# A change to a kernel

A Trainium2 kernel in raw Bass. Each change is traced through the code before it is run; then its result is given, and at the end why.

## The inputs

From the reference program:

~~~python
kernel_name = 'mk_prb_d1_jaxref_r8_989fe9'
_drawn_inputs = setup_inputs
def setup_inputs(seed: int=0):
    np.random.seed(seed)
    _w = jnp.asarray
    def _L0_attn_setup():
        import jax, jax.numpy as jnp
        import numpy as np
        H = 16
        TOPK_RATIO = 0.05
        LN_EPS = 1e-05
        def _layernorm(t, gamma, beta):
            mu = t.mean(-1, keepdims=True)
            var = t.var(-1, keepdims=True)
            return (t - mu) * jax.lax.rsqrt(var + LN_EPS) * gamma + beta
        key = jax.random.key(seed)
        ks = jax.random.split(key, 4)
        B, N, C = (2, 256, 128)
        x = jax.random.normal(ks[0], (B, N, C), dtype=jnp.float32)
        Wqkv = jax.random.normal(ks[1], (3 * C, C), dtype=jnp.float32) * (1.0 / np.sqrt(C))
        Wproj = jax.random.normal(ks[2], (C, C), dtype=jnp.float32) * (1.0 / np.sqrt(C))
        return {'x': x, 'Wqkv': Wqkv, 'bqkv': jnp.zeros((3 * C,), jnp.float32), 'q_gamma': jnp.ones((C // H,), jnp.float32), 'q_beta': jnp.zeros((C // H,), jnp.float32), 'k_gamma': jnp.ones((C // H,), jnp.float32), 'k_beta': jnp.zeros((C // H,), jnp.float32), 'alpha': jnp.full((H,), 0.5, jnp.float32), 'Wproj': Wproj, 'bproj': jnp.zeros((C,), jnp.float32)}
    _L0_attn_in = _L0_attn_setup()
    def _L0_ffn_setup():
        import jax, jax.numpy as jnp
        import numpy as np
        NUM_OPS, B, T, D = (8, 8, 64, 128)
        key = jax.random.key(seed)
        k1, k2, k3, k4 = jax.random.split(key, 4)
        x = jax.random.normal(k1, (B, T, D), dtype=jnp.float32)
        W = jax.random.normal(k2, (NUM_OPS, D, D), dtype=jnp.float32) * 0.02
        b = jnp.zeros((NUM_OPS, D), dtype=jnp.float32)
        logits = 0.001 * jax.random.normal(k3, (NUM_OPS,), dtype=jnp.float32)
        u = jax.random.uniform(k4, (NUM_OPS,), dtype=jnp.float32, minval=1e-06, maxval=1.0 - 1e-06)
        return {'x': x, 'W': W, 'b': b, 'logits': logits, 'u': u}
    _L0_ffn_in = _L0_ffn_setup()
    _d = {'L0_attn_x': _L0_attn_in['x'], 'L0_attn_Wqkv': _L0_attn_in['Wqkv'], 'L0_attn_bqkv': _L0_attn_in['bqkv'], 'L0_attn_q_gamma': _L0_attn_in['q_gamma'], 'L0_attn_q_beta': _L0_attn_in['q_beta'], 'L0_attn_k_gamma': _L0_attn_in['k_gamma'], 'L0_attn_k_beta': _L0_attn_in['k_beta'], 'L0_attn_alpha': _L0_attn_in['alpha'], 'L0_attn_Wproj': _L0_attn_in['Wproj'], 'L0_attn_bproj': _L0_attn_in['bproj'], 'L0_ffn_W': _L0_ffn_in['W'], 'L0_ffn_b': _L0_ffn_in['b'], 'L0_ffn_logits': _L0_ffn_in['logits'], 'L0_ffn_u': _L0_ffn_in['u']}
    _x0 = _d['L0_attn_x']
    _d['L0_attn_x'] = jax.random.normal(jax.random.fold_in(jax.random.key(seed), 1), (32, 256, 128), dtype=_x0.dtype)
    del _x0
    return _d
def setup_inputs(seed=0):
    import zlib
    import numpy as np
    out = dict(_drawn_inputs(seed))
    spreads = {'L0_attn_bqkv': (0.0, 0.1),
     'L0_attn_q_gamma': (1.0, 0.2),
     'L0_attn_q_beta': (0.0, 0.1),
     'L0_attn_k_gamma': (1.0, 0.2),
     'L0_attn_k_beta': (0.0, 0.8),
     'L0_attn_alpha': (0.5, 0.6),
     'L0_attn_bproj': (0.0, 0.1),
     'L0_ffn_b': (0.0, 0.1)}
    factors = {}
    for name, (base, spread) in spreads.items():
        noise = np.random.default_rng([zlib.crc32(name.encode()), seed]).standard_normal(out[name].shape)
        drawn = base * np.exp(spread * noise) if base else spread * noise
        out[name] = jnp.asarray(drawn.astype(out[name].dtype))
    for name, factor in factors.items():
        out[name] = (out[name] * factor).astype(out[name].dtype)
    return out
~~~

## The kernel

This version passes the check below. Parts that the changes do not touch are left out, as marked.

~~~python
from contextlib import ExitStack
import numpy as np
import concourse.bass as bass
from concourse import mybir
F32 = mybir.dt.float32
BF16 = mybir.dt.bfloat16
ALU = mybir.AluOpType
ACT = mybir.ActivationFunctionType
AX_X = mybir.AxisListType.X
P = 128
H = 16
D = 8
C = H * D
N = 256
NT = N // P
TOPK = max(1, int(N * 0.05))
LN_EPS = 1e-5
SUM_EPS = 1e-8
SHARE_MIN = 1e-20
Z_EPS = 1e-6
SIDE_SCALE = float(np.float32(D) ** -0.25)
UNITS = H // 2
TILES = 4
QUADS = H // 4
VW = 32
VA = D + 1
REMOVED = -1.0
HUGE = float(2 ** 40)
PARTS = 3
SLOTS = [(0, 0), (0, 1), (0, 2), (1, 0), (1, 1), (1, 2), (2, 0), (2, 1)]
SLOTS_OF = ((slice(0, 3), slice(3, 6), slice(6, 8)), (slice(0, 8, 3), slice(1, 8, 3), slice(2, 8, 3)))
ROWS = len(SLOTS) * D
POOL_TILES = (3, 2, 4, 3, 4, 3, 3, 2)
POOL_SUM = sum(POOL_TILES)
POOL_UPTO = tuple(sum(POOL_TILES[:v]) for v in range(UNITS + 1))
RING = 8
FIRST = 4
XRING = 4
STEPS = 5
GROUPS = 2 * NT * H
def wait(engine, semaphore, value):
    if isinstance(value, int) and value <= 0:
        return None
    return engine.wait_ge(semaphore, value)
def wait_alone(engine, semaphore, value, passed):
    w = wait(engine, semaphore, value)
    if w is not None:
        w.then_inc(passed, 1)
def build(nc, x, Wqkv, bqkv, q_gamma, q_beta, k_gamma, k_beta, alpha, Wproj, bproj, W, bW, logits, u, y):
    B = x.shape[0]
    OPS = W.shape[0]
    assert x.shape[1:] == (N, C) and 2 * ROWS == P
    for side in range(2):
        for p in range(PARTS):
            assert [parts[side] for parts in SLOTS[SLOTS_OF[side][p]]] == [p] * sum(parts[side] == p for parts in SLOTS)
    scratch = nc.dram_tensor("part_slots", (2, H * ROWS, N), BF16, kind="Internal").ap()
    x_t = x.rearrange("b (t p) c -> b p t c", p=P)
    y_t = y.rearrange("b (t p) c -> b p t c", p=P)
    def exists(batch):
        return not isinstance(batch, int) or 0 <= batch < B
    with ExitStack() as ctx:
        def sb(name, shape, dt=F32):
            return ctx.enter_context(nc.sbuf_tensor(name, shape, dt))
        def ps(name, shape, dt=F32):
            return ctx.enter_context(nc.psum_tensor(name, shape, dt))
        def sem(name):
            return ctx.enter_context(nc.semaphore(name))
        ident = sb("ident", [P, P])
        minus_huge = sb("minus_huge", [P, P], BF16)
        minus_one = sb("minus_one", [P, P], BF16)
        gather = sb("gather", [P, P])
        eps_ident = sb("eps_ident", [P, P])
        own_head = sb("own_head", [P, H, VA])
        ones_row = sb("ones_row", [1, P])
        eps_row = sb("eps_row", [1, H, VA])
        w_in = sb("w_in", [P, 4, P])
        w_qk = sb("w_qk", [P, 2 * C])
        w_v = sb("w_v", [P, C])
        w_proj = sb("w_proj", [P, C])
        w_mean = sb("w_mean", [P, 2 * H])
# ... lines 81 to 98 left out
        x_sb = sb("x_sb", [P, 2, NT, C])
# ... lines 100 to 102 left out
        rsqrt = sb("rsqrt", [P, 4, GROUPS + NT])
        x_shift = sb("x_shift", [P, 2, NT])
        xn = sb("xn", [P, NT, C])
# ... lines 106 to 122 left out
        v_aug = sb("v_aug", [P, 2, NT, H, VW])
# ... lines 124 to 130 left out
        sums_rec, lin_rec, k_rec = (over_rec[:, i * NT * H:(i + 1) * NT * H] for i in range(3))
        lin = sb("lin", [P, 2, NT, C])
        x_res = sb("x_res", [P, NT, C])
        top = sb("top", [P, 2, TILES, 9])
        drop = sb("drop", [P, 2, TILES, 9])
        e8 = sb("e8", [P, 2, TILES, 8])
        next8 = sb("next8", [P, RING, TILES, 8])
        rest = sb("rest", [P, TILES, N])
        e = sb("e", [P, RING, TILES, N])
        below = sb("below", [P, RING, TILES, N], BF16)
        kept = sb("kept", [P, 4, 2, NT, N])
        z = sb("z", [P, 2, NT, H])
        oT = sb("oT", [P, 2, QUADS, N])
        o_sparse = sb("o_sparse", [P, NT, C])
        osT = sb("osT", [P, N])
        out_sb = sb("out_sb", [P, NT, C])
        score_ps = ps("score_ps", [P, 2, 2, NT, N])
        turn_ps = ps("turn_ps", [P, 2, NT, N])
        pv_ps = ps("pv_ps", [P, 512])
        work_ps = ps("work_ps", [P, 512])
        names = """wqk_loaded wvp_loaded bq_loaded gb_loaded gate_loaded ops_loaded even_x_loaded odd_x_loaded res_loaded y_stored
            pool_const pool_step gather_ready ident_ready setup_p setup_q gate_step
            wqk_copied w_vpT wvp_copied wqk_ready bqk_ready gb_ready gate_diff gate_logs mix_ready wv_ready bv_ready head_ready bout_ready
            scores_ready top_ready rest_ready next_ready drop_ready e8_ready waits_passed
            exp_done below_pool below_act turn_ready turn_copied pv_ready pv_copied
            x_stats x_mean rsqrt_step rsqrt_ready newton xn_ready
            w_xT xT_copied w_qk_ready sq_ready sq_step raw_ready ss_ready
            n_step qkn_ready w_qkT w_rest part_ready slots_written first_loaded slots_loaded
            dmax_ready dsub_ready dexp_ready ksum_step ksum_ready over_logs over_ready feat_ready
            w_v_ready v_copied w_kv kv_ready w_qfT qfT_copied w_lin lin_copied lin_ready
            w_turn sums_copied eps_ready osp_ready w_osT osT_copied w_out y_ready""".split()
        s = {n: sem(n) for n in names}
        x_loaded = (s["even_x_loaded"], s["odd_x_loaded"])
        block = ctx.enter_context(nc.Block())
        def iterations(engine, body):
            for it in range(-2, B + 2):
                body(it, it % 2, it % XRING)
        @block.sync
        def _(sp):
            sp.dma_start(x_sb[:, 0], x_t[0]).then_inc(x_loaded[0], 16)
            sp.dma_start(b_row[:, :], bqkv.partition_broadcast(PARTS)).then_inc(s["bq_loaded"], 16)
            sp.dma_start(mix[:, 0, :], alpha.partition_broadcast(P)).then_inc(s["gate_loaded"], 16)
# ... lines 173 to 175 left out
            sp.dma_start(w_in[:, 3, :], Wproj).then_inc(s["wvp_loaded"], 16)
            sp.dma_start(x_sb[:, 1], x_t[1]).then_inc(x_loaded[1], 16)
            for i, (g_in, b_in) in enumerate(((q_gamma, q_beta), (k_gamma, k_beta))):
                sp.dma_start(gamma_in[:, i, :], g_in.partition_broadcast(P)).then_inc(s["gb_loaded"], 16)
# ... lines 180 to 183 left out
            def store(it):
                if exists(it - 2):
                    wait_alone(sp, s["y_ready"], it - 1, s["waits_passed"])
                    sp.dma_start(y_t[it - 2], out_sb[:]).then_inc(s["y_stored"], 16)
            def body(it, par, xr):
# ... lines 189 to 195 left out
                if exists(it + 1):
# ... lines 197 to 208 left out
                    for units, loaded in ((slice(0, FIRST), "first_loaded"), (slice(FIRST, UNITS), "slots_loaded")):
                        for side, dst in enumerate((q_slots, k_slots)):
                            sp.dma_start(dst[:, nxt, units],
                                         scratch[side].rearrange("(g p) n -> p g n", p=P)[:, units]).then_inc(
                                             s[loaded], 16)
                store(it)
# ... lines 215 to 217 left out
        def _(pool):
            def select(out, op, fill, base_, pattern, mult, n):
                pool.wait_ge(s["pool_step"], n)
                return nc.gpsimd.affine_select(out=out, in_=out, compare_op=op, fill=fill, base=base_,
                                               pattern=pattern, channel_multiplier=mult)
            nc.gpsimd.memset(ident[:], 0.0).then_inc(s["pool_step"], 1)
            select(ident[:], ALU.not_equal, 1.0, 0, [[-1, P]], 1, 1).then_inc(s["ident_ready"], 1)
            nc.gpsimd.memset(minus_huge[:], 0.0).then_inc(s["pool_step"], 1)
            nc.gpsimd.memset(own_head[:], 1.0).then_inc(s["pool_step"], 1)
            nc.gpsimd.memset(ones_row[:], 1.0).then_inc(s["pool_const"], 1)
            nc.gpsimd.memset(ones3[:], 1.0).then_inc(s["gather_ready"], 1)
            nc.gpsimd.memset(v_aug[:], 0.0).then_inc(s["pool_step"], 1)
            select(minus_huge[:], ALU.not_equal, -HUGE, 0, [[-1, P]], 1, 4).then_inc(s["pool_const"], 1)
            select(own_head[:], ALU.is_ge, 0.0, 0, [[-D, H], [0, VA]], 1, 4).then_inc(s["pool_step"], 1)
            select(own_head[:], ALU.is_ge, 0.0, D - 1, [[D, H], [0, VA]], -1, 5).then_inc(s["pool_const"], 1)
            for par in range(2):
                nc.gpsimd.memset(v_aug[:, par, :, :, D:VA], 1.0).then_inc(s["pool_const"], 1)
            nc.gpsimd.memset(top[:], 0.0).then_inc(s["pool_const"], 1)
            nc.gpsimd.memset(eps_row[:], 0.0).then_inc(s["pool_step"], 1)
            pool.wait_ge(s["pool_step"], 6)
            nc.gpsimd.memset(eps_row[:, :, D:VA], Z_EPS).then_inc(s["pool_const"], 1)
            nc.gpsimd.memset(gather[:], 0.0).then_inc(s["pool_step"], 1)
            nc.gpsimd.memset(minus_one[:], 0.0).then_inc(s["pool_step"], 1)
            used = gather[:, 0:4 * VA].rearrange("p (j e) -> p j e", e=VA)
            spare = gather[:, 4 * VA:].rearrange("p (j e) -> p j e", e=VW - VA)
            select(used, ALU.not_equal, 1.0, 0, [[-VW, 4], [-1, VA]], 1, 7).then_inc(s["gather_ready"], 1)
            select(spare, ALU.not_equal, 1.0, -VA, [[-VW, 4], [-1, VW - VA]], 1, 7).then_inc(s["gather_ready"], 1)
            select(minus_one[:], ALU.not_equal, -1.0, 0, [[-1, P]], 1, 8).then_inc(s["gather_ready"], 1)
            pool.wait_ge(s["pool_const"], 7)
            gb = gamma[:].rearrange("p a h d -> p (a h d)")
            bb = beta[:].rearrange("p a h d -> p (a h d)")
            def halves(ap):
                return ap.rearrange("p (t f) -> p t f", t=NT)
            def heads(ap):
                return ap.rearrange("p (g d) -> p g d", d=D)
            def spread(ap):
                return ap.unsqueeze(2).to_broadcast([P, NT * 2 * H, D])
            def refine(it):
                lo = 0 if exists(it + 1) else GROUPS
                hi = GROUPS + NT if exists(it + 2) else GROUPS
                n = STEPS * (it + 2)
                v, r, half, out = (rsqrt[:, i, lo:hi] for i in range(4))
                pool.wait_ge(s["rsqrt_ready"], 2 * (it + 3))
                nc.gpsimd.tensor_tensor(half, half, v, ALU.mult).then_inc(s["newton"], 1)
                wait_alone(pool, s["newton"], n + 1, s["waits_passed"])
                nc.gpsimd.tensor_scalar(half, half, -1.0, 1.5, ALU.mult, ALU.add).then_inc(s["newton"], 1)
                pool.wait_ge(s["newton"], n + 2)
                nc.gpsimd.tensor_tensor(out, r, half, ALU.mult).then_inc(s["newton"], 1)
            def shift(it):
                n = STEPS * (it + 2)
                pool.wait_ge(s["newton"], n + 3)
                nc.gpsimd.tensor_tensor(x_shift[:, 0], moments[:, GROUPS:, 0], rsqrt[:, 3, GROUPS:],
                                        ALU.mult).then_inc(s["newton"], 1)
                wait_alone(pool, s["newton"], n + 4, s["waits_passed"])
                nc.gpsimd.tensor_scalar(x_shift[:, 1], x_shift[:, 0], -1.0, None, ALU.mult).then_inc(s["newton"], 1)
            def normalise(it, n):
                if n == 0:
                    pool.wait_ge(s["raw_ready"], it + 2)
                    pool.wait_ge(s["newton"], STEPS * (it + 2) + 3)
                    nc.gpsimd.tensor_tensor(heads(qk_a[:]), heads(qk_raw[:]), spread(rsqrt[:, 3, 0:GROUPS]),
                                            ALU.mult).then_inc(s["n_step"], 1)
                else:
                    pool.wait_ge(s["n_step"], 2 * (it + 1) + n)
                    dst, src, other, op, done = (
                        (qk_b, qk_a, gb, ALU.mult, "n_step"), (qkn, qk_b, bb, ALU.add, "qkn_ready"))[n - 1]
                    nc.gpsimd.tensor_tensor(halves(dst[:]), halves(src[:]),
                                            other.unsqueeze(1).to_broadcast([P, NT, 2 * C]),
                                            op).then_inc(s[done], 1)
            step = [0]
            def setup(ins):
                step[0] += 1
                ins.then_inc(s["setup_q"], 1)
                pool.wait_ge(s["setup_q"], step[0])
            def stage_shares():
# ... lines 292 to 316 left out
                nc.gpsimd.tensor_tensor(v4, v4, mix[:, 3, :].unsqueeze(2).to_broadcast([P, H, D]),
                                        ALU.mult).then_inc(s["wv_ready"], 1)
                nc.gpsimd.tensor_scalar(eps_ident[:], ident[:], SUM_EPS, None, ALU.mult).then_inc(s["eps_ready"], 1)
            def body(it, par, xr):
                nxt = 1 - par
                for u_ in range(UNITS):
# ... lines 323 to 325 left out
                    if exists(it):
                        q = u_ % 2
                        wait(pool, s["e8_ready"], g - 1)
                        wait_alone(pool, s["top_ready"], TILES * (g + 1), s["waits_passed"])
                        nc.gpsimd.tensor_tensor(drop[:, q], top[:, q], top[:, q, :, 1:2].to_broadcast(
                            [P, TILES, 9]), ALU.subtract).then_inc(s["drop_ready"], 1)
                    if u_ == 0 and it >= 0 and exists(it + 1):
                        pool.wait_ge(s["sq_ready"], it + 2)
                        src = qk_sq[:].rearrange("p (g d) -> p g d", d=D)
                        for i, (dst, w) in enumerate(((sq_half[:], 4), (sq_quarter[:], 2),
                                                      (moments[:, 0:GROUPS, 1:2], 1))):
                            if i:
                                pool.wait_ge(s["sq_step"], 2 * it + i)
                            nc.gpsimd.tensor_tensor(dst, src[:, :, 0:w], src[:, :, w:2 * w], ALU.add).then_inc(
                                s["sq_step" if i < 2 else "ss_ready"], 1)
                            src = dst
                    if u_ == 2 and it >= 0 and exists(it + 1):
                        normalise(it, 1)
                    if u_ == 3 and it >= 0 and exists(it + 1):
                        normalise(it, 2)
                    if exists(it if u_ >= 2 else it - 1):
                        r = (u_ - 2) % RING
                        for t in range(POOL_TILES[r]):
                            wait_alone(pool, s["next_ready"], TILES * (g - 2) + t + 1, s["waits_passed"])
                            nc.gpsimd.tensor_scalar(below[:, r, t, :], e[:, r, t, :],
                                                    next8[:, r, t, TOPK - 9:TOPK - 8], None,
                                                    ALU.is_lt).then_inc(s["below_pool"], 1)
                    if u_ == 1 and it >= 0 and (exists(it + 1) or exists(it + 2)):
                        refine(it)
                    if u_ == 1 and it >= 0 and exists(it + 1):
                        normalise(it, 0)
                    if u_ == 3 and it >= 0 and exists(it + 1):
                        pool.wait_ge(s["dmax_ready"], it + 2)
                        nc.gpsimd.tensor_tensor(heads(d_sub[:]), heads(qkn[:]), spread(d_max[:]),
                                                ALU.subtract).then_inc(s["dsub_ready"], 1)
                    if u_ == 4 and it >= -1 and exists(it + 2):
                        shift(it)
                    if u_ == 0 and exists(it - 1):
                        pool.wait_ge(s["over_ready"], it + 1)
                        nc.gpsimd.tensor_tensor(lin[:, nxt].rearrange("p t (h d) -> p (t h) d", d=D),
                                                lin_raw[:, :, 0:D],
                                                lin_rec.unsqueeze(2).to_broadcast([P, NT * H, D]),
                                                ALU.mult).then_inc(s["lin_ready"], 1)
                    if u_ == 5 and exists(it + 1):
                        pool.wait_ge(s["dexp_ready"], it + 2)
                        src = qk_exp[:, nxt, :, 1, :].rearrange("p t (h d) -> p t h d", d=D)
                        for i, (dst, w) in enumerate(((k_half[:], 4), (k_quarter[:], 2),
                                                      (k_sum.unsqueeze(2), 1))):
                            if i:
                                pool.wait_ge(s["ksum_step"], 2 * (it + 1) + i)
                            dst = dst.rearrange("p (t h) w -> p t h w", t=NT)
                            nc.gpsimd.tensor_tensor(dst, src[:, :, :, 0:w], src[:, :, :, w:2 * w], ALU.add).then_inc(
                                s["ksum_step" if i < 2 else "ksum_ready"], 1)
                            src = dst
                    if u_ == 7 and exists(it + 1):
                        pool.wait_ge(s["over_ready"], it + 2)
                        pool.wait_ge(s["dexp_ready"], it + 2)
                        nc.gpsimd.tensor_tensor(k_feat[:].rearrange("p t (h d) -> p t h d", d=D),
                                                qk_exp[:, nxt, :, 1, :].rearrange("p t (h d) -> p t h d", d=D),
                                                k_rec.rearrange("p (t h) -> p t h", t=NT).unsqueeze(3).to_broadcast(
                                                    [P, NT, H, D]), ALU.mult).then_inc(s["feat_ready"], 1)
                    if u_ == 7 and exists(it - 1):
                        pool.wait_ge(s["over_ready"], it + 2)
                        nc.gpsimd.tensor_tensor(o_sparse[:].rearrange("p t (h d) -> p (t h) d", d=D),
                                                sums_sb[:, :, 0:D],
# ... lines 391 to 396 left out
            def setup(ins):
                step[0] += 1
                ins.then_inc(s["setup_p"], 1)
                dve.wait_ge(s["setup_p"], step[0])
# ... lines 401 to 413 left out
            def newton(cols, n):
                v, r, half, out = (rsqrt[:, i, cols] for i in range(4))
                dve.wait_ge(s["rsqrt_ready"], 2 * (n // STEPS + 1))
                nc.vector.tensor_tensor(half, half, v, ALU.mult).then_inc(s["newton"], 1)
                alone(s["newton"], n + 1)
                nc.vector.tensor_scalar(half, half, -1.0, 1.5, ALU.mult, ALU.add).then_inc(s["newton"], 1)
                dve.wait_ge(s["newton"], n + 2)
                nc.vector.tensor_tensor(out, r, half, ALU.mult).then_inc(s["newton"], 1)
# ... lines 422 to 455 left out
            def stage_squares():
                dve.wait_ge(s["sq_ready"], 1)
                nc.vector.tensor_reduce(moments[:, 0:GROUPS, 1], qk_sq[:].rearrange("p (g d) -> p g d", d=D), AX_X, ALU.add).then_inc(
                    s["ss_ready"], 1)
            def stage_normalise():
                newton(slice(0, GROUPS + NT), STEPS)
                def heads(ap):
                    return ap.rearrange("p (g d) -> p g d", d=D)
                def halves(ap):
                    return ap.rearrange("p (t f) -> p t f", t=NT)
                def spread(ap):
                    return ap.unsqueeze(2).to_broadcast([P, NT * 2 * H, D])
# ... lines 468 to 495 left out
            def stage_select():
                dve.wait_ge(s["ops_loaded"], 16 * 3)
                for dst, src, n in ((w_sel, w_ops, P), (b_sel, b_ops, PARTS)):
                    setup(nc.vector.tensor_tensor(src[:], src[:], gate[0:n, 8, :].unsqueeze(2).to_broadcast([n, OPS, C]),
                                                  ALU.mult))
                    setup(nc.vector.tensor_tensor(src[:, 0:4], src[:, 0:4], src[:, 4:8], ALU.add))
                    setup(nc.vector.tensor_tensor(src[:, 0:2], src[:, 0:2], src[:, 2:4], ALU.add))
                    setup(nc.vector.tensor_tensor(dst[:], src[:, 0], src[:, 1], ALU.add))
            def stage_out_bias():
                setup(nc.vector.tensor_tensor(b_out[:], b_out[:], b_sel[:], ALU.add))
                in_parts(b_out[:], slice(3 * C, 4 * C)).then_inc(s["bout_ready"], 1)
            def alone(semaphore, value):
                wait_alone(dve, semaphore, value, s["waits_passed"])
            def body(it, par, xr):
                nxt = 1 - par
                def largest(g, q, t):
                    alone(s["scores_ready"], g + 1)
                    nc.vector.max(top[:, q, t, 1:9], score_ps[:, q, t // 2, t % 2, :]).then_inc(s["top_ready"], 1)
                def remove(u_, t):
                    g1 = it * UNITS + u_ - 1
                    wait(dve, s["next_ready"], TILES * (g1 - 1) + t + 1)
                    alone(s["e8_ready"], g1 + 1)
                    nc.vector.match_replace(rest[:, t, :], e8[:, (u_ - 1) % 2, t, :], e[:, (u_ - 1) % RING, t, :],
                                            REMOVED).then_inc(s["rest_ready"], 1)
                def following(u_, t):
                    alone(s["rest_ready"], TILES * (it * UNITS + u_ - 1) + t + 1)
                    nc.vector.max(next8[:, (u_ - 1) % RING, t, :], rest[:, t, :]).then_inc(s["next_ready"], 1)
# ... lines 523 to 584 left out
        def _(act):
# ... lines 586 to 591 left out
            def stage_gate():
                act.wait_ge(s["gate_diff"], 1)
                act.wait_ge(s["gate_loaded"], 16 * 3)
                nc.scalar.activation(gate[:, 9, :], gate[:, 3, :], ACT.Exp,
                                     accum_out=gate[:, 5, 0:1]).then_inc(s["gate_step"], 1)
                nc.scalar.activation(gate[:, 10, :], gate[:, 1, :], ACT.Ln).then_inc(s["gate_step"], 1)
                nc.scalar.activation(mix[:, 1, :], mix[:, 0, :], ACT.Exp, scale=-1.0).then_inc(s["gate_logs"], 1)
                act.wait_ge(s["gate_step"], 2)
                nc.scalar.activation(gate[:, 5, 1:2], gate[:, 5, 0:1], ACT.Ln)
                nc.scalar.activation(gate[:, 6, :], gate[:, 10, :], ACT.Ln, scale=-1.0).then_inc(s["gate_logs"], 1)
# ... lines 602 to 620 left out
            def over_range(it):
                first = 0 if exists(it - 1) else 1 if exists(it) else 2
                last = 3 if exists(it + 1) else 2 if exists(it) else 1
                return first * NT * H, last * NT * H
            def body(it, par, xr):
                nxt = 1 - par
                for u_ in range(UNITS):
# ... lines 628 to 645 left out
                    if u_ == 3 and exists(it):
                        act.wait_ge(s["w_lin"], it + 1)
                        wait(act, s["lin_ready"], it)
                        nc.scalar.copy(lin_raw.rearrange("p g e -> p (g e)"), work_ps[:, 0:NT * H * VA]).then_inc(
                            s["lin_copied"], 1)
                    if u_ == 4 and exists(it + 1):
                        act.wait_ge(s["w_qkT"], it + 2)
                        wait(act, s["slots_written"], 16 * 2 * PARTS * (it + 1))
                        nc.scalar.copy(part[:, 0], work_ps[:].rearrange("p (a n) -> p a n", a=2)).then_inc(
                            s["part_ready"], 1)
                    if u_ == 6 and exists(it + 1):
# ... lines 657 to 660 left out
                    if exists(it):
                        act.wait_ge(s["drop_ready"], g + 1)
                        if u_ == 0:
                            wait(act, s["w_turn"], it - 1)
                        wait(act, s["turn_ready"], g - RING + 1)
                        for t in range(TILES):
                            nc.scalar.activation(e[:, u_ % RING, t, :], score_ps[:, u_ % 2, t // 2, t % 2, :], ACT.Exp,
                                                 bias=drop[:, u_ % 2, t, 0:1],
                                                 accum_out=z[:, par, t % 2, 2 * u_ + t // 2:2 * u_ + t // 2 + 1]
                                                 ).then_inc(s["exp_done"], 1)
                        nc.scalar.activation(e8[:, u_ % 2], drop[:, u_ % 2, :, 1:9], ACT.Exp).then_inc(s["e8_ready"], 1)
                    if exists(it if u_ >= 2 else it - 1):
                        r = (u_ - 2) % RING
                        act.wait_ge(s["next_ready"], TILES * (g - 1))
                        for t in range(POOL_TILES[r], TILES):
                            nc.scalar.activation(below[:, r, t, :], e[:, r, t, :], ACT.Relu, scale=-1.0,
                                                 bias=next8[:, r, t, TOPK - 9:TOPK - 8]).then_inc(s["below_act"], 1)
                    if u_ % 2 == 0 and exists(it if u_ >= 6 else it - 1):
                        act.wait_ge(s["pv_ready"], it * QUADS + (u_ - 6) // 2 + 1)
                        if u_ == 6:
                            wait(act, s["w_turn"], it - 1)
                        nc.scalar.copy(oT[:, par if u_ >= 6 else nxt, (u_ - 6) // 2 % 4], pv_ps[:, 0:N]).then_inc(
                            s["pv_copied"], 1)
                    if u_ == 5 and exists(it - 1):
                        act.wait_ge(s["w_turn"], it)
                        wait(act, s["osp_ready"], it - 1)
                        nc.scalar.copy(sums_sb.rearrange("p g e -> p (g e)"), pv_ps[:, 0:NT * H * VA]).then_inc(
                            s["sums_copied"], 1)
                    if u_ == 0 and exists(it):
                        act.wait_ge(s["w_qfT"], it + 1)
                        wait(act, s["w_lin"], it)
                        nc.scalar.copy(qfT[:], work_ps[:, 0:N]).then_inc(s["qfT_copied"], 1)
                    if u_ in (4, 5) and exists(it + 1):
                        p = u_ - 3
                        act.wait_ge(s["w_rest"], 2 * (it + 1) + p)
                        nc.scalar.copy(part[:, p], work_ps[:].rearrange("p (a n) -> p a n", a=2)).then_inc(
                            s["part_ready"], 1)
                    if u_ == (5 if it == -1 else 4) and exists(it + 1):
                        act.wait_ge(s["dsub_ready"], it + 2)
                        nc.scalar.activation(qk_exp[:, nxt].rearrange("p t a c -> p (t a c)"), d_sub[:], ACT.Exp,
                                             scale=1.0 / SIDE_SCALE).then_inc(s["dexp_ready"], 1)
                    if u_ == 3 and exists(it - 2):
                        act.wait_ge(s["w_out"], it - 1)
                        wait(act, s["y_stored"], 16 * (it - 2))
                        nc.scalar.copy(out_sb[:], pv_ps[:, 0:NT * C].rearrange("p (t c) -> p t c", t=NT)).then_inc(
                            s["y_ready"], 1)
                    if u_ == 5 and exists(it + 2):
                        act.wait_ge(s["newton"], STEPS * (it + 3))
                        wait(act, s["w_xT"], it + 3)
                        for t in range(NT):
                            nc.scalar.activation(xn[:, t], x_sb[:, par, t], ACT.Identity, scale=rsqrt[:, 3, GROUPS + t:GROUPS + t + 1],
                                                 bias=x_shift[:, 1, t:t + 1]).then_inc(s["xn_ready"], 1)
                    if u_ == 6 and it >= -1 and (exists(it + 1) or exists(it) or exists(it - 1)):
                        if exists(it + 1):
                            act.wait_ge(s["ksum_ready"], it + 2)
                        if exists(it):
                            act.wait_ge(s["lin_copied"], it + 1)
                        if exists(it - 1):
# ... lines 719 to 722 left out
                    if u_ == 6 and exists(it + 2):
                        act.wait_ge(s["w_xT"], it + 4)
                        nc.scalar.copy(xnT[:, (xr + 2) % XRING], work_ps[:, 0:N]).then_inc(s["xT_copied"], 1)
                    if u_ == 7 and exists(it + 2):
                        act.wait_ge(s["w_qk_ready"], it + 3)
                        nc.scalar.activation(qk_sq[:], work_ps[:], ACT.Square,
                                             scale=float(D ** -0.5)).then_inc(s["sq_ready"], 1)
                        wait(act, s["n_step"], 2 * (it + 2))
                        nc.scalar.copy(qk_raw[:], work_ps[:]).then_inc(s["raw_ready"], 1)
                    if (it, u_) == (-2, 7):
                        act.wait_ge(s["w_vpT"], 1)
                        nc.scalar.copy(w_v[:], pv_ps[:, 0:C])
                        nc.scalar.copy(w_proj[:], pv_ps[:, C:2 * C]).then_inc(s["wvp_copied"], 1)
            iterations(act, body)
        @block.tensor
        def _(pe):
# ... lines 739 to 744 left out
            def body(it, par, xr):
                nxt = 1 - par
                def scores(u_):
# ... lines 748 to 751 left out
                    if v_ == FIRST:
                        pe.wait_ge(s["slots_loaded"], 32 * (it + 1))
                    wait_alone(pe, s["exp_done"], TILES * (g1 - 1), s["waits_passed"])
                    for t in range(TILES):
                        hh, nt = t // 2, t % 2
# ... lines 757 to 760 left out
                def turn(u_):
                    g2 = it * UNITS + u_ - 4
                    r = (u_ - 4) % RING
                    batch = it if u_ >= 4 else it - 1
                    pe.wait_ge(s["below_pool"], POOL_SUM * batch + POOL_UPTO[r + 1])
                    wait(pe, s["below_act"], (UNITS * TILES - POOL_SUM) * batch + TILES * (r + 1) - POOL_UPTO[r + 1])
                    wait(pe, s["turn_copied"], g2)
                    for hh in range(2):
                        for nt in range(NT):
                            t = 2 * hh + nt
                            for mc in range(NT):
                                dst = turn_ps[:, hh, mc, nt * P:(nt + 1) * P]
                                keys = slice(mc * P, (mc + 1) * P)
                                mm(dst, e[:, r, t, keys], ident[:], start=True, stop=False, is_transpose=True)
                                last = mm(dst, below[:, r, t, keys], minus_huge[:], start=False, stop=True)
                    last.then_inc(s["turn_ready"], 1)
                def product(u_):
                    quad = it * QUADS + (u_ - 6) // 2
                    side = par if u_ >= 6 else nxt
                    q = (u_ - 6) // 2 % 4
                    pe.wait_ge(s["turn_copied"], 2 * (quad + 1))
                    wait(pe, s["pv_copied"], quad)
                    if u_ == 6:
                        wait(pe, s["sums_copied"], it)
                    if u_ == 2 and exists(it - 2):
                        pe.wait_ge(s["osT_copied"], it - 1)
                    if u_ == 4 and exists(it - 2):
                        pe.wait_ge(s["y_ready"], it - 1)
                    for mc in range(NT):
                        for j in range(4):
                            v_ = 2 * q + j // 2
                            last = mm(pv_ps[32 * j:32 * (j + 1), 0:N], v_aug[:, side, mc, 4 * q + j, :],
                                      kept[:, v_ % 4, j % 2, mc, :], start=(mc == 0), stop=(mc == NT - 1),
                                      tile_position=(0, 32 * j))
                    last.then_inc(s["pv_ready"], 1)
                def sums():
                    pe.wait_ge(s["pv_copied"], QUADS * it)
                    for t in range(NT):
                        for q in range(QUADS):
                            at = (t * QUADS + q) * 4 * VA
                            mm(pv_ps[:, at:at + 4 * VA], oT[:, nxt, q, t * P:(t + 1) * P], gather[:, 0:4 * VA],
                               start=(t == 0 and q == 0), stop=False, skip_group_check=True)
                    if it == 1:
                        pe.wait_ge(s["eps_ready"], 1)
                    for t in range(NT):
                        over_t = pv_ps[:, t * H * VA:(t + 1) * H * VA].rearrange("p (h e) -> p h e", e=VA)[:, :, D]
                        last = mm(over_t, eps_ident[:], z[:, nxt, t, :], start=False, stop=True, skip_group_check=True)
                    last.then_inc(s["w_turn"], 1)
                def remainder(p):
                    pe.wait_ge(s["part_ready"], PARTS * (it + 1) + p + 1)
                    mm(work_ps[:], minus_one[:], part[:, p].rearrange("p a n -> p (a n)"), start=False,
                       stop=True, skip_group_check=True).then_inc(s["w_rest"], 1)
                def early(u_):
# ... lines 814 to 816 left out
                            pe.wait_ge(s["raw_ready"], it + 2)
                        else:
                            pe.wait_ge(s["v_copied"], it + 1)
                        for t in range(NT):
                            last = nc.tensor.transpose(work_ps[:, t * P:(t + 1) * P], qk_exp[:, par, t, 0, :], ident[:])
                        last.then_inc(s["w_qfT"], 1)
                    if u_ == 1 and exists(it - 2):
                        pe.wait_ge(s["osp_ready"], it - 1)
                        pe.wait_ge(s["lin_ready"], it - 1)
                        pe.wait_ge(s["pv_copied"], QUADS * it - 2 if exists(it - 1) else QUADS * B)
                        for t in range(NT):
                            dst = pv_ps[:, t * P:(t + 1) * P]
                            mm(dst, o_sparse[:, t, :], ident[:], start=True, stop=False, is_transpose=True)
                            last = mm(dst, lin[:, par, t, :], ident[:], start=False, stop=True, is_transpose=True)
                        last.then_inc(s["w_osT"], 1)
                    if u_ == 3 and exists(it - 2):
                        pe.wait_ge(s["osT_copied"], it - 1)
                        pe.wait_ge(s["pv_copied"], QUADS * it - 1 if exists(it - 1) else QUADS * B)
                        pe.wait_ge(s["bout_ready"], 1)
                        pe.wait_ge(s["res_loaded"], 16 * (it - 1))
                        for t in range(NT):
                            dst = pv_ps[:, t * C:(t + 1) * C]
                            mm(dst, ident[:], x_res[:, t, :], start=True, stop=False)
                            mm(dst, xnT[:, (xr - 2) % XRING, t * P:(t + 1) * P], w_sel[:], start=False, stop=False)
                            mm(dst, ones3[:], bias3[:, 3 * C:4 * C], start=False, stop=False)
                            last = mm(dst, osT[:, t * P:(t + 1) * P], w_proj[:], start=False, stop=True)
                        last.then_inc(s["w_out"], 1)
# ... lines 844 to 851 left out
                            dst = work_ps[:, t * C:(t + 1) * C]
                            mm(dst, xnT[:, (xr + 1) % XRING, t * P:(t + 1) * P], w_v[:], start=True, stop=False)
                            last = mm(dst, ones3[:], bias3[:, 2 * C:3 * C], start=False, stop=True)
                        last.then_inc(s["w_v_ready"], 1)
                    if u_ == 7 and exists(it + 2):
                        pe.wait_ge(s["xT_copied"], it + 4)
                        if it == -2:
                            pe.wait_ge(s["wqk_ready"], 1)
                            pe.wait_ge(s["pool_const"], 7)
                            pe.wait_ge(s["gather_ready"], 4)
                        for t in range(NT):
                            dst = work_ps[:, t * 2 * C:(t + 1) * 2 * C]
                            mm(dst, xnT[:, (xr + 2) % XRING, t * P:(t + 1) * P], w_qk[:], start=True, stop=False)
                            if it == -2 and t == 0:
                                pe.wait_ge(s["bqk_ready"], 1)
                            last = mm(dst, ones3[:], bias3[:, 0:2 * C], start=False, stop=True)
                        last.then_inc(s["w_qk_ready"], 1)
                def late(u_):
                    if u_ == 1 and exists(it):
# ... lines 871 to 884 left out
                    if u_ == 3 and exists(it + 1):
                        wait(pe, s["lin_copied"], it + 1)
                        pe.wait_ge(s["qkn_ready"], it + 2)
                        for side in range(2):
# ... lines 889 to 903 left out
                def other_weights():
                    pe.wait_ge(s["wvp_loaded"], 16 * 2)
                    for i in range(2):
                        last = nc.tensor.transpose(pv_ps[:, i * P:(i + 1) * P], w_in[:, 2 + i, :], ident[:])
                    last.then_inc(s["w_vpT"], 1)
# ... lines 909 to 922 left out
_NAMES = ["L0_attn_x", "L0_attn_Wqkv", "L0_attn_bqkv", "L0_attn_q_gamma", "L0_attn_q_beta", "L0_attn_k_gamma",
          "L0_attn_k_beta", "L0_attn_alpha", "L0_attn_Wproj", "L0_attn_bproj", "L0_ffn_W", "L0_ffn_b",
          "L0_ffn_logits", "L0_ffn_u"]
def kernel(**inputs):
# ... lines 927 to 930 left out
    for name in _NAMES:
        a = np.ascontiguousarray(inputs[name])
        arrays[f"in_{name}"] = a
        args.append(nc.dram_tensor(f"in_{name}", a.shape, mybir.dt.from_np(a.dtype), kind="ExternalInput").ap())
    shape = arrays["in_L0_attn_x"].shape
    args.append(nc.dram_tensor("out_y", shape, F32, kind="ExternalOutput").ap())
# ... lines 937 to 940 left out
~~~

## The check

Each version is built for the chip and then run in the instruction-level simulator with its race detector on. The run must end, and the outputs must be finite and agree with the reference within bounds. A version can fail by a data race, a semaphore race, a deadlock, NaN or inf, wrong values, a read of memory that it has not written, or a refusal by the build. The simulator fills memory that was never written with NaN and refuses most reads of bytes that still belong to an earlier tile. The race detector takes semaphore waits and drains, with what follows from them, as order. Queue order serves between TensorE's matmuls and transposes, except in the row-tile case below; on another engine it does not order a compute instruction's write after an earlier compute instruction's read, whatever the distance. It also counts as data races, when nothing orders them, two engines on one PSUM bank and 32-partition quadrant, reads included; two matmuls from different row tiles of one tiling mode into one bank and quadrant; and two Pool instructions in which different Q7 cores both read or both write the same 16 partitions, the cores being counted from each operand's start partition. A wait on an engine's compute instruction covers its earlier compute instructions. Most reads of SBUF or PSUM bytes last written under another tensor's name are refused, padding included.

## Change 1, to the kernel above

~~~diff
--- before.py
+++ after.py
@@ -30,7 +30,7 @@
 SLOTS = [(0, 0), (0, 1), (0, 2), (1, 0), (1, 1), (1, 2), (2, 0), (2, 1)]
 SLOTS_OF = ((slice(0, 3), slice(3, 6), slice(6, 8)), (slice(0, 8, 3), slice(1, 8, 3), slice(2, 8, 3)))
 ROWS = len(SLOTS) * D
-POOL_TILES = (3, 2, 4, 3, 4, 3, 3, 2)
+POOL_TILES = (3, 3, 3, 3, 3, 3, 3, 3)
 POOL_SUM = sum(POOL_TILES)
 POOL_UPTO = tuple(sum(POOL_TILES[:v]) for v in range(UNITS + 1))
 RING = 8
@@ -68,7 +68,7 @@
         ident = sb("ident", [P, P])
         minus_huge = sb("minus_huge", [P, P], BF16)
         minus_one = sb("minus_one", [P, P], BF16)
-        gather = sb("gather", [P, P])
+        gather = sb("gather", [P, 4 * VA])
         eps_ident = sb("eps_ident", [P, P])
         own_head = sb("own_head", [P, H, VA])
         ones_row = sb("ones_row", [1, P])
@@ -137,10 +137,11 @@
         next8 = sb("next8", [P, RING, TILES, 8])
         rest = sb("rest", [P, TILES, N])
         e = sb("e", [P, RING, TILES, N])
+        gap = sb("gap", [P, 2, TILES, N], BF16)
         below = sb("below", [P, RING, TILES, N], BF16)
         kept = sb("kept", [P, 4, 2, NT, N])
         z = sb("z", [P, 2, NT, H])
-        oT = sb("oT", [P, 2, QUADS, N])
+        oT = sb("oT", [P, 2, QUADS // 2, 2, N])
         o_sparse = sb("o_sparse", [P, NT, C])
         osT = sb("osT", [P, N])
         out_sb = sb("out_sb", [P, NT, C])
@@ -152,7 +153,7 @@
             pool_const pool_step gather_ready ident_ready setup_p setup_q gate_step
             wqk_copied w_vpT wvp_copied wqk_ready bqk_ready gb_ready gate_diff gate_logs mix_ready wv_ready bv_ready head_ready bout_ready
             scores_ready top_ready rest_ready next_ready drop_ready e8_ready waits_passed
-            exp_done below_pool below_act turn_ready turn_copied pv_ready pv_copied
+            exp_done gap_step below_pool below_act turn_ready turn_copied pv_ready pv_copied
             x_stats x_mean rsqrt_step rsqrt_ready newton xn_ready
             w_xT xT_copied w_qk_ready sq_ready sq_step raw_ready ss_ready
             n_step qkn_ready w_qkT w_rest part_ready slots_written first_loaded slots_loaded
@@ -238,10 +239,8 @@
             nc.gpsimd.memset(eps_row[:, :, D:VA], Z_EPS).then_inc(s["pool_const"], 1)
             nc.gpsimd.memset(gather[:], 0.0).then_inc(s["pool_step"], 1)
             nc.gpsimd.memset(minus_one[:], 0.0).then_inc(s["pool_step"], 1)
-            used = gather[:, 0:4 * VA].rearrange("p (j e) -> p j e", e=VA)
-            spare = gather[:, 4 * VA:].rearrange("p (j e) -> p j e", e=VW - VA)
+            used = gather[:].rearrange("p (j e) -> p j e", e=VA)
             select(used, ALU.not_equal, 1.0, 0, [[-VW, 4], [-1, VA]], 1, 7).then_inc(s["gather_ready"], 1)
-            select(spare, ALU.not_equal, 1.0, -VA, [[-VW, 4], [-1, VW - VA]], 1, 7).then_inc(s["gather_ready"], 1)
             select(minus_one[:], ALU.not_equal, -1.0, 0, [[-1, P]], 1, 8).then_inc(s["gather_ready"], 1)
             pool.wait_ge(s["pool_const"], 7)
             gb = gamma[:].rearrange("p a h d -> p (a h d)")
@@ -345,11 +344,15 @@
                         normalise(it, 2)
                     if exists(it if u_ >= 2 else it - 1):
                         r = (u_ - 2) % RING
-                        for t in range(POOL_TILES[r]):
-                            wait_alone(pool, s["next_ready"], TILES * (g - 2) + t + 1, s["waits_passed"])
-                            nc.gpsimd.tensor_scalar(below[:, r, t, :], e[:, r, t, :],
-                                                    next8[:, r, t, TOPK - 9:TOPK - 8], None,
-                                                    ALU.is_lt).then_inc(s["below_pool"], 1)
+                        half, many = u_ % 2, POOL_TILES[r]
+                        for t in range(many):
+                            pool.wait_ge(s["next_ready"], TILES * (g - 2) + t + 1)
+                            nc.gpsimd.tensor_scalar(gap[:, half, t, :], e[:, r, t, :], -1.0,
+                                                    next8[:, r, t, TOPK - 9:TOPK - 8], ALU.mult,
+                                                    ALU.add).then_inc(s["gap_step"], 1)
+                        pool.wait_ge(s["gap_step"], POOL_SUM * ((g - 2) // UNITS) + POOL_UPTO[r + 1])
+                        nc.gpsimd.tensor_scalar(below[:, r, 0:many], gap[:, half, 0:many], HUGE, 0.0, ALU.min,
+                                                ALU.max).then_inc(s["below_pool"], many)
                     if u_ == 1 and it >= 0 and (exists(it + 1) or exists(it + 2)):
                         refine(it)
                     if u_ == 1 and it >= 0 and exists(it + 1):
@@ -366,6 +369,12 @@
                                                 lin_raw[:, :, 0:D],
                                                 lin_rec.unsqueeze(2).to_broadcast([P, NT * H, D]),
                                                 ALU.mult).then_inc(s["lin_ready"], 1)
+                    if u_ == 4 and it >= -1 and exists(it + 2):
+                        pool.wait_ge(s["newton"], STEPS * (it + 3))
+                        wait(pool, s["w_xT"], it + 3)
+                        for t in range(NT):
+                            nc.gpsimd.tensor_scalar(xn[:, t], x_sb[:, par, t], rsqrt[:, 3, GROUPS + t:GROUPS + t + 1],
+                                                    x_shift[:, 1, t:t + 1], ALU.mult, ALU.add).then_inc(s["xn_ready"], 1)
                     if u_ == 5 and exists(it + 1):
                         pool.wait_ge(s["dexp_ready"], it + 2)
                         src = qk_exp[:, nxt, :, 1, :].rearrange("p t (h d) -> p t h d", d=D)
@@ -675,11 +684,11 @@
                         for t in range(POOL_TILES[r], TILES):
                             nc.scalar.activation(below[:, r, t, :], e[:, r, t, :], ACT.Relu, scale=-1.0,
                                                  bias=next8[:, r, t, TOPK - 9:TOPK - 8]).then_inc(s["below_act"], 1)
-                    if u_ % 2 == 0 and exists(it if u_ >= 6 else it - 1):
+                    if u_ in (0, 4) and exists(it - 1):
                         act.wait_ge(s["pv_ready"], it * QUADS + (u_ - 6) // 2 + 1)
-                        if u_ == 6:
-                            wait(act, s["w_turn"], it - 1)
-                        nc.scalar.copy(oT[:, par if u_ >= 6 else nxt, (u_ - 6) // 2 % 4], pv_ps[:, 0:N]).then_inc(
+                        if u_ == 0:
+                            wait(act, s["w_turn"], it - 2)
+                        nc.scalar.copy(oT[:, nxt, u_ // 4].rearrange("p a n -> p (a n)"), pv_ps[:]).then_inc(
                             s["pv_copied"], 1)
                     if u_ == 5 and exists(it - 1):
                         act.wait_ge(s["w_turn"], it)
@@ -704,9 +713,9 @@
                         wait(act, s["y_stored"], 16 * (it - 2))
                         nc.scalar.copy(out_sb[:], pv_ps[:, 0:NT * C].rearrange("p (t c) -> p t c", t=NT)).then_inc(
                             s["y_ready"], 1)
-                    if u_ == 5 and exists(it + 2):
-                        act.wait_ge(s["newton"], STEPS * (it + 3))
-                        wait(act, s["w_xT"], it + 3)
+                    if u_ == 5 and it == -2:
+                        act.wait_ge(s["newton"], STEPS)
+                        act.wait_ge(s["w_xT"], 1)
                         for t in range(NT):
                             nc.scalar.activation(xn[:, t], x_sb[:, par, t], ACT.Identity, scale=rsqrt[:, 3, GROUPS + t:GROUPS + t + 1],
                                                  bias=x_shift[:, 1, t:t + 1]).then_inc(s["xn_ready"], 1)
@@ -778,27 +787,26 @@
                     quad = it * QUADS + (u_ - 6) // 2
                     side = par if u_ >= 6 else nxt
                     q = (u_ - 6) // 2 % 4
+                    half = 1 - q % 2
                     pe.wait_ge(s["turn_copied"], 2 * (quad + 1))
-                    wait(pe, s["pv_copied"], quad)
+                    wait(pe, s["pv_copied"], quad // 2)
                     if u_ == 6:
                         wait(pe, s["sums_copied"], it)
-                    if u_ == 2 and exists(it - 2):
-                        pe.wait_ge(s["osT_copied"], it - 1)
                     if u_ == 4 and exists(it - 2):
                         pe.wait_ge(s["y_ready"], it - 1)
                     for mc in range(NT):
                         for j in range(4):
                             v_ = 2 * q + j // 2
-                            last = mm(pv_ps[32 * j:32 * (j + 1), 0:N], v_aug[:, side, mc, 4 * q + j, :],
+                            last = mm(pv_ps[32 * j:32 * (j + 1), half * N:(half + 1) * N], v_aug[:, side, mc, 4 * q + j, :],
                                       kept[:, v_ % 4, j % 2, mc, :], start=(mc == 0), stop=(mc == NT - 1),
                                       tile_position=(0, 32 * j))
                     last.then_inc(s["pv_ready"], 1)
                 def sums():
-                    pe.wait_ge(s["pv_copied"], QUADS * it)
+                    pe.wait_ge(s["pv_copied"], QUADS // 2 * it)
                     for t in range(NT):
                         for q in range(QUADS):
                             at = (t * QUADS + q) * 4 * VA
-                            mm(pv_ps[:, at:at + 4 * VA], oT[:, nxt, q, t * P:(t + 1) * P], gather[:, 0:4 * VA],
+                            mm(pv_ps[:, at:at + 4 * VA], oT[:, nxt, q // 2, 1 - q % 2, t * P:(t + 1) * P], gather[:],
                                start=(t == 0 and q == 0), stop=False, skip_group_check=True)
                     if it == 1:
                         pe.wait_ge(s["eps_ready"], 1)
@@ -823,7 +831,7 @@
                     if u_ == 1 and exists(it - 2):
                         pe.wait_ge(s["osp_ready"], it - 1)
                         pe.wait_ge(s["lin_ready"], it - 1)
-                        pe.wait_ge(s["pv_copied"], QUADS * it - 2 if exists(it - 1) else QUADS * B)
+                        pe.wait_ge(s["pv_copied"], QUADS // 2 * it - 1 if exists(it - 1) else QUADS // 2 * B)
                         for t in range(NT):
                             dst = pv_ps[:, t * P:(t + 1) * P]
                             mm(dst, o_sparse[:, t, :], ident[:], start=True, stop=False, is_transpose=True)
@@ -831,7 +839,6 @@
                         last.then_inc(s["w_osT"], 1)
                     if u_ == 3 and exists(it - 2):
                         pe.wait_ge(s["osT_copied"], it - 1)
-                        pe.wait_ge(s["pv_copied"], QUADS * it - 1 if exists(it - 1) else QUADS * B)
                         pe.wait_ge(s["bout_ready"], 1)
                         pe.wait_ge(s["res_loaded"], 16 * (it - 1))
                         for t in range(NT):
@@ -858,7 +865,7 @@
                         if it == -2:
                             pe.wait_ge(s["wqk_ready"], 1)
                             pe.wait_ge(s["pool_const"], 7)
-                            pe.wait_ge(s["gather_ready"], 4)
+                            pe.wait_ge(s["gather_ready"], 3)
                         for t in range(NT):
                             dst = work_ps[:, t * 2 * C:(t + 1) * 2 * C]
                             mm(dst, xnT[:, (xr + 2) % XRING, t * P:(t + 1) * P], w_qk[:], start=True, stop=False)
~~~

### Trace

1. Hunks in order.
- `POOL_TILES` becomes all 3: `POOL_SUM` = 24, `POOL_UPTO[v]` = 3v.
- `gather` shrinks to [128, 36].
- New `gap` [128, 2, 4, 256] bf16; `oT` reshaped to [128, 2, 2, 2, 256].
- New semaphore `gap_step`.
- `spare` select removed: one `gather_ready` increment fewer.
- Pool `below`: three writes of `gap`, one clamp, `below_pool` += 3.
- Pool writes `xn` at `u_ == 4`, `it >= -1`.
- Act copies all of `pv_ps` into `oT` at `u_` 0 and 4.
- Act writes `xn` only at `it == -2`.
- `product`: half-bank output, `pv_copied` wait `quad // 2`, `osT_copied` wait removed.
- `sums`, `early(1)`, `early(3)`: `pv_copied` rescaled or removed, `oT` reindexed.
- `gather_ready` wait 4 → 3.

2. Setup. `gather_ready` is incremented by the `ones3` memset, the `used` select and the `minus_one` select: 3 in total, equal to the wait. `gap` adds 2·4·256·2 = 4096 bytes per partition, `gather` returns 368, `oT` keeps its size; the full sum cannot be formed, as lines 81 to 130 are mostly left out.

3. Mask values. `gap` = next8 − e, clamped to [0, 2^40], equals Act's `Relu(-e + next8)` on the other tiles. bf16 keeps the sign, and e equal to the threshold gives exactly 0. `turn` adds `below` × −2^40, the arithmetic the Act tiles feed already. The old counts sum to 3+2+4+3+4+3+3+2 = 24, so the totals stand.

4. Mask counts. With g = 8·it + u_: it=0, u_=2 gives g−2 = 0, r=0, `gap_step` wait 0+3 = 3 after three increments. it=1, u_=0: g−2 = 6, r=6, wait 21, seventh unit, 21 increments. it=32, u_=1: g−2 = 255, wait 24·31+24 = 768, the total. PE waits `below_pool` ≥ 24·batch + 3(r+1), always a whole step of 3, and `below_act` ≥ 8·batch + (r+1), one Act tile per unit. Only tiles 0:3 of `gap` are read, and those are written.

5. Is the reuse of `gap[:, half]` ordered? The clamp of unit U−2 reads the half that unit U overwrites; queue order does not serve. Unit U−1's clamp stands behind `pool.wait_ge(s["gap_step"], ...)`, which names U−1's `gap` writes; those come later on Pool than clamp U−2, and a wait on an instruction covers its earlier ones. That wait precedes unit U's writes and closes it. `below[:, r]` against PE's earlier `turn`: `next_ready` ← `rest_ready` ← `e8_ready` ← Act's `turn_ready` wait `g - RING + 1`, unchanged.

6. `xn` on Pool. `newton` ≥ 5(it+3) is the last step of `shift(it)`: n = 5(it+2), fifth increment n+5. `w_xT` ≥ it+3 is the old wait and frees `xn`. Two fp32 pointer scalars in SBUF, all operands starting at partition 0. At it=−2 Act waits `newton` 5 and `w_xT` 1, the old formula's values. Pool's writes at it=−1 wait for `newton` 10 and `w_xT` 2, the transpose that consumed Act's two increments, so the `xn_ready` increments stay in sequence. The reload of `x_sb` and the writers of `rsqrt` rows 0 and 1 are left out; row 3 and `x_shift` are rewritten by Pool behind later `newton` waits. PE's transpose lines are left out; Act's `w_xT` ≥ it+4 at `u_ == 6` follows the earlier producer without a visible cycle.

7. `product` addresses. u_=6: q=0, half 1; u_=0: (−6)//2 = −3, q=1, half 0; u_=2: q=2, half 1; u_=4: q=3, half 0. Each group runs `start=(mc == 0)` to `stop`, before the next group in the quadrant opens. The Trainium skill, PSUM — Partial Sum Buffer, states that a first matmul clears the written-bits of the bank and quadrant, not the data, so q=0's finished result in columns 256:512 survives q=1. `oT[:, nxt, q // 2, 1 - q % 2]` gives q=0 → [0,1], q=1 → [0,0], q=2 → [1,1], q=3 → [1,0], matching the copy. `early(1)` and `early(3)` write columns 0:256 only, so q=2 in 256:512 survives `early(3)` as data.

8. `pv_copied` counts. Copies run at (it,0) and (it,4) for it=1..32; after (it,0) the count is 2·it−1. it=1: u_=0 waits `pv_ready` 2, u_=4 waits 4. `product` at it=1: u_=0 quad 1, wait 0; u_=2 quad 2, wait 1; u_=4 quad 3, wait 1; u_=6 quad 4, wait 2. `sums` waits 2·it, `early(1)` 2·it−1, and 64 at it=33, the total. `oT[:, nxt]` was last read by `sums` of it−2, the increment number it−2 of `w_turn`, as waited.

9. Removed `pv_copied` wait in `early(3)`. It covered the copy at u_=2, which no longer exists. The (it,0) copy is covered by `early(1)`'s wait, earlier on PE. The (it,4) copy follows `pv_ready`, and `product(4)` waits `y_ready` it−1 for the `out_sb` read. Nothing is left open there.

10. Removed `osT_copied` wait in `product(2)`. At it=2, `early(1)` writes `pv_ps[:, 0:256]` and increments `w_osT` to 1. Some engine must copy it to `osT` and increment `osT_copied`; PE cannot read PSUM and Pool cannot reach it, so Act or DVE reads the bank. That copy's line is left out. `product(2)` now writes columns 256:512 of the same tensor, [128, 512] fp32 = 2048 bytes, one bank, all four quadrants. The same page says disjoint columns in one bank and quadrant still collide, and the check counts that as a race.

11. Does another wait order the pair? `product(2)` at it=2 has quad 6: `pv_copied` ≥ 3 is the (2,0) copy, which precedes `early(1)`. `turn_copied` ≥ 14 names the copy of turn g2 = 13, issued at u_=1 (16+1−4). It covers the `osT` copy if both sit on one engine with `osT` first; both lines are left out. `wait(pe, s["turn_copied"], g2)` in `turn(2)` is the same value 14. `scores` waits `exp_done` 4(g1−1), two units back, which for `scores(1)`, the last before `product(2)`, reaches Act's u_=0; `below_act` for `turn(2)` names r=6, Act's u_=0. The `osT` copy needs `w_osT` from PE's u_=1. The next printed wait on it is in `early(3)`, after `product(2)`. In the printed lines the read is unordered against the write in either direction, and the removed line was the one that ordered them.

12. Weighing. Counts, indices, values and `gap` reuse close. The one open place is the write of `product(2)` into `pv_ps` against the `osT` copy, first at it=2, u_=2; it is structural and would be seen on any schedule unless a left-out line orders that copy before the turn copy. A refusal for space or for the Pool increment of 3 would come earlier but is not shown by the printed lines. The forecast is a PSUM bank race.

Verdict before the run: it fails with a data race (chance of passing: 30 in 100).

### Result

The version failed with a data race.

~~~text
PsumBankConflict: PSUM bank conflict (core 0): PE WRITE(pv_ps) and the earlier Activation READ(pv_ps) both use PSUM bank 6, partitions 0-31, and nothing orders them: the earlier instruction is Activation instruction #184 and engine PE is only synchronized with Activation instructions through #183.
Prior Instruction I-13214 : ACT TensorCopy wait:S[w_osT]>=1 out=[dt.float32@osT_set:[[256, 128], [1, 256]]] in=[dt.float32@pv_ps_set:[[512, 128], [1, 256]]]  update:S[osT_copied]++1
Current Instruction I-18258 :  PE Matmult wait:S[pv_copied]>=3 out=[dt.float32@pv_ps_set+256:[[512, 32], [1, 256]]] in=[dt.float32@kept_set:[[4096, 128], [1, 256]], dt.float32@v_aug_set+1280:[[2048, 128], [1, 32]]] start_tensor_calc=True stop_tensor_calc=False tile_size=(128, 32) tile_position=(0, 0) 
~~~

## Trying a fix

Steps 10 and 11 found it. I-13214 is the Act copy into `osT` from `pv_ps`, released by `w_osT` ≥ 1. I-18258 is `product(2)` at it=2: `pv_copied` ≥ 3, offset 256. PE is ordered only through Act #183; the copy is #184, in bank 6.

~~~diff
--- before.py
+++ after.py
@@ -793,4 +793,6 @@
                     if u_ == 6:
                         wait(pe, s["sums_copied"], it)
+                    if u_ == 2 and exists(it - 2):
+                        pe.wait_ge(s["osT_copied"], it - 1)
                     if u_ == 4 and exists(it - 2):
                         pe.wait_ge(s["y_ready"], it - 1)
~~~

At it=2 the restored wait asks `osT_copied` ≥ 1, the increment of the reported copy, so the read ends before `product(2)` writes; at it=32 it asks 31. The passing kernel held this wait and `early(3)` repeats its count, so a deadlock is unlikely. `product(4)` and `sums` keep their waits. The main risk is a later fault hidden so far, likely around left-out lines for `x_sb` or the last iterations. Chance of passing: 88 in 100.

The patched version passed the check.

The run confirms that the restored `osT_copied` wait removes the reported conflict and that no later fault shows in the simulator; the patched version was not run on a chip. The patch cures the fault. It gives up only the overlap of `product(2)` with the `osT` copy, which the bank rule forbids, and takes back one removed wait; the rest of the change stays.

## Why change 1 failed

The deciding rule comes from the check and from the Trainium skill, PSUM — Partial Sum Buffer: two engines on one bank and quadrant must be ordered, whichever columns they touch. Before the change, the `osT_copied` wait in `product` at `u_ == 2` protected this pair. A chip would be harmed whenever the two overlap in time: that page reports `PSUM_COLLISION`, status 1004, and wrong data for the colliding reader (not run on a chip).

The trace in hindsight. Step 10 decided it, and it holds: it tied the removed `osT_copied` wait to `product(2)` writing another part of the bank being copied out. Steps 10 and 11 rested on the left-out `osT` copy and turn copy; the message settles that ScalarE does the `osT` copy and that no wait of PE up to that write reaches it. Steps 2 and 6 rested on left-out lines too. The doubts in step 12 about space and the Pool increment of 3 are settled: the build accepted both, and the patched version keeps them, along with the `gap` reuse and the Pool `xn` writes.

To carry over. When a change moves a matmul's output to other columns of the same PSUM tensor and drops a wait on a copy out of it, check whether both column ranges lie in one 2 KiB bank and quadrant. If they do, the write and the copy must still be ordered, in one direction or the other: the wait is needed unless another wait already orders them.
